# A change to a kernel

A Trainium2 kernel in raw Bass. Each change is traced through the code before it is run; then its result is given, and at the end why.

## The inputs

The reference program's inputs, by name, type and shape:

~~~text
L0_attn_x: float32 [8, 512, 128]
L0_attn_input_norm_w: float32 [128]
L0_attn_ffn_norm_w: float32 [128]
L0_attn_in_proj_W: float32 [128, 512]
L0_attn_conv_W: float32 [4, 1, 256]
L0_attn_conv_b: float32 [256]
L0_attn_dt_W: float32 [256, 256]
L0_attn_dt_b: float32 [256]
L0_attn_B_W: float32 [256, 64]
L0_attn_C_W: float32 [256, 64]
L0_attn_A_log: float32 [64]
L0_attn_out_proj_W: float32 [256, 128]
L0_attn_gate_W: float32 [128, 256]
L0_attn_up_W: float32 [128, 256]
L0_attn_down_W: float32 [256, 128]
L0_ffn_k0: bool [256, 512]
L0_ffn_k1: bool [512, 512]
L0_ffn_k2: bool [512, 128]
L0_ffn_s0: float32 []
L0_ffn_s1: float32 []
L0_ffn_s2: float32 []
~~~

## The kernel

This version passes the check below. Parts that the changes do not touch are left out, as marked.

~~~python
from contextlib import ExitStack
import concourse.bass as bass
from concourse import mybir
F32 = mybir.dt.float32
BF16 = mybir.dt.bfloat16
U8 = mybir.dt.uint8
ALU = mybir.AluOpType
ACT = mybir.ActivationFunctionType
P = 128
EPS = 1e-5
DT_MIN, DT_MAX = 0.001, 0.1
def mamba_and_binary_mlp_block(nc: bass.Bass, x, norm_w, ffn_w, in_w, conv_w, conv_b, dt_w, dt_b, b_w, c_w,
                               a_log, out_w, gate_w, up_w, down_w, k0, k1, k2, s0, s1, s2, out):
    B, T, D = x.shape
    E = in_w.shape[1] // 2
    N = a_log.shape[0]
    I = gate_w.shape[1]
    H1, H2 = k0.shape[1], k1.shape[1]
    EH = E // P
    IH = I // P
    NJ = T // P
    NP = 3
    Q = B // 2
    TAPS = conv_w.shape[0]
    PAD_L = (TAPS - 1) // 2
    TPAD = T + TAPS - 1
    assert D == P and 2 * N == P and T % P == 0
    TC = 16
    NC = T // TC
    HALF = B // 2
    HQ = Q // 2
    HROW = P // 2
    UROWS = NP * NP * HALF
    assert UROWS <= HROW
    QE = Q * E
    SELF = QE // 2
    RING = 4
    STEPS = 2 * TC
    LAG = 3
    TS = 4
    NDEC = 3
    NACC = 3
    BTS = STEPS // TS
    CYCLE = 3
    assert TS == NJ and CYCLE * BTS % NDEC == 0 and CYCLE * STEPS % NACC == 0
    TG = STEPS
    NG = T // TG
    BODIES = T // STEPS
    GT = TG // TC
    GTOK = GT * P
    u_stage = nc.dram_tensor("u_stage", (2, NP, HALF, T, E), BF16, kind="Internal").ap()
    dt_stage = nc.dram_tensor("dt_stage", (2, T // TS, Q, TS, E), F32, kind="Internal").ap()
    b_stage = nc.dram_tensor("b_stage", (NP, B, T, 2 * N), BF16, kind="Internal").ap()
    with ExitStack() as ctx:
        def sb(name, shape, dt=F32):
            return ctx.enter_context(nc.sbuf_tensor(name, shape, dt))
        def sem(name):
            return ctx.enter_context(nc.semaphore(name))
        ps = ctx.enter_context(nc.psum_tensor("ps", [P, 8, 512], F32))
        ident = sb("ident", [P, P])
        zero_w = sb("zero_w", [P, P])
        mhalf = sb("mhalf", [P, NJ])
        w_out = sb("w_out", [P, EH, D])
        w_gate = sb("w_gate", [P, I])
        w_up = sb("w_up", [P, I])
        w_down = sb("w_down", [P, IH, D])
# ... lines 67 to 87 left out
        def settle(eng):
            eng.wait_ge(weights, NWEIGHTS)
        def wait_all(eng, waits):
            settle(eng)
            for s, v in waits:
                if not (isinstance(v, int) and v <= 0):
                    eng.wait_ge(s, v)
        c1 = ctx.enter_context(ExitStack())
        x_tok = c1.enter_context(nc.sbuf_tensor("x_tok", [P, B, NJ, D], F32))
        w_in = c1.enter_context(nc.sbuf_tensor("w_in", [P, 2 * E], F32))
        w_tap = c1.enter_context(nc.sbuf_tensor("w_tap", [P, TAPS, E], F32))
        w_dt = c1.enter_context(nc.sbuf_tensor("w_dt", [P, EH, E], F32))
        cb_raw = c1.enter_context(nc.sbuf_tensor("cb_raw", [P, EH, 2, N], F32))
        w_cb = c1.enter_context(nc.sbuf_tensor("w_cb", [P, EH, 2, P], F32))
        dtb_bc = c1.enter_context(nc.sbuf_tensor("dtb_bc", [P, E], F32))
        with ExitStack() as c0:
            conv_bc = c0.enter_context(nc.sbuf_tensor("conv_bc", [P, TAPS, E], F32))
            with nc.Block() as block:
# ... lines 106 to 110 left out
                loads = [
# ... lines 112 to 115 left out
                    (w_out[:], out_w.rearrange("(h p) d -> p h d", p=P)),
                    (w_gate[:], gate_w), (w_up[:], up_w), (w_down[:], down_w.rearrange("(h p) d -> p h d", p=P)),
                    (fw_col[:], ffn_w.unsqueeze(1)),
                    (a_col[0:P:2, 0:1], a_log.unsqueeze(1)), (a_col[1:P:2, 0:1], a_log.unsqueeze(1)),
# ... lines 120 to 122 left out
                NFIRST = 16 * len(first_loads)
                NWEIGHTS = 16 * len(loads)
# ... lines 125 to 127 left out
                def _(sp):
                    sp.dma_start(x_rows[:, 0:2], tokens_in[:, 0:2]).then_inc(x_first_loaded, 16)
                    for dst, src in first_loads:
                        sp.dma_start(dst, src, allow_slow_non_contiguous=True).then_inc(first_weights, 16)
                @block.gpsimd
                def _(pool):
                    nc.gpsimd.memset(ident[:], 0.0).then_inc(const_zero, 1)
                    nc.gpsimd.memset(zero_w[:], 0.0)
                    nc.gpsimd.memset(mhalf[:], -0.5)
                    nc.gpsimd.memset(eps_t[:], EPS)
                    nc.gpsimd.memset(inv_d[:], 1.0 / D)
                    pool.wait_ge(const_zero, 1)
                    nc.gpsimd.affine_select(out=ident[:], in_=ident[:], compare_op=ALU.not_equal, fill=1.0, base=0,
                                            pattern=[[-1, P]], channel_multiplier=1).then_inc(const_done, 1)
                @block.vector
                def _(dve):
                    dve.wait_ge(first_weights, NFIRST)
                    for k in range(TAPS):
                        tap = nc.vector.tensor_tensor(w_tap[:, k, :], w_in[:, 0:E], conv_bc[:, k, :], ALU.mult)
                    tap.then_inc(taps_ready, 1)
        with c1:
            def pb(name, shape, dt=F32):
                return c1.enter_context(nc.sbuf_tensor(name, shape, dt))
# ... lines 151 to 169 left out
            S = {n: sem(n) for n in names.split()}
            STORES = 3
            def batches(eng, slot, filling=None):
                def run(q, bb):
                    def at(stage, d):
                        sq, sbb = q + (bb + d) // 2, (bb + d) % 2
                        if not isinstance(q, int) or 0 <= sq * 2 + sbb < B:
                            stage(sq, sbb)
                    slot(at)
# ... lines 179 to 187 left out
            def after(eng, name, n, per=1, back=0):
                if isinstance(n, int) and n - back < 0:
                    return
                eng.wait_ge(S[name], (n - back + 1) * per)
            NRM, BT, XC, DTT, CB, XCT = 0, 1, 2, 4, 6, 6
            with nc.Block() as block:
                @block.sync
                def _(sp):
                    for dst, src in loads:
                        sp.dma_start(dst, src, allow_slow_non_contiguous=True).then_inc(weights, 16)
                    sp.dma_start(x_rows[:, 2:B], tokens_in[:, 2:B]).then_inc(x_rest_loaded, 16)
                    def store(q, bb):
# ... lines 200 to 220 left out
                def _(pool):
# ... lines 222 to 241 left out
                    def log_err(q, bb):
                        n = q * 2 + bb
                        after(pool, "p_ready", n)
                        after(pool, "dt0_ready", n, back=1)
                        nc.gpsimd.tensor_tensor(soft[:, 2], soft[:, 2], soft[:, 1], ALU.subtract
                                                ).then_inc(S["log_err_ready"], 1)
                    def first_rest(q, bb):
                        n = q * 2 + bb
                        after(pool, "u_hi_ready", n)
                        after(pool, "u_split", n, back=1)
                        nc.gpsimd.tensor_tensor(u_rest[:], u_tok[:], u_parts[:, bb, 0], ALU.subtract
                                                ).then_inc(S["u_r1_ready"], 1)
                    def second_rest(q, bb):
                        n = q * 2 + bb
                        after(pool, "u_mid_ready", n)
                        nc.gpsimd.tensor_tensor(u_parts[:, bb, 2], u_rest[:], u_parts[:, bb, 1], ALU.subtract
                                                ).then_inc(S["u_split"], 1)
                    def slot(at):
                        at(norms, 1)
                        at(first_rest, -2)
                        at(log_err, -1)
                        at(second_rest, -2)
                    def prepare_scan():
                        pool.wait_ge(weights, NWEIGHTS)
                        for bb in range(2):
                            for kind in range(2):
                                m = nc.gpsimd.tensor_copy(w_cb[:, :, bb, (bb + kind) % 2:P:2], cb_raw[:, :, kind])
                        m.then_inc(S["cb_placed"], 1)
                        nc.gpsimd.memset(b_rows[:, 0], 0.0)
                    batches(pool, slot, prepare_scan)
                @block.tensor
                def _(pe):
                    pe.wait_ge(const_done, 1)
                    pe.wait_ge(taps_ready, 1)
                    def transpose_normed(q, bb):
                        n = q * 2 + bb
                        after(pe, "normed_ready", n)
                        after(pe, "z_ready", n, back=1)
                        for j in range(NJ):
                            m = nc.tensor.transpose(ps[:, NRM, j * P:(j + 1) * P], normed[:, bb, j], ident[:])
                        m.then_inc(S["normed_t_ready"], 1)
                    def project(q, bb):
# ... lines 284 to 286 left out
                        for h in range(EH):
                            for k in range(TAPS):
                                m = nc.tensor.matmul(ps[:, XC + h, :], w_tap[:, k, h * P:(h + 1) * P],
                                                     n_feat[:, bb, k:k + T], start=(k == 0), stop=(k == TAPS - 1))
                            m.then_inc(S["xc_proj_ready"], 1)
                        after(pe, "b_copied", n, back=1)
                        for h in range(EH):
                            m = nc.tensor.matmul(ps[:, NRM + h, :], w_in[:, E + h * P:E + (h + 1) * P],
                                                 n_feat[:, bb, PAD_L:PAD_L + T], start=True, stop=True)
                        m.then_inc(S["z_proj_ready"], 1)
                    def dt_products(q, bb):
                        n = q * 2 + bb
                        if isinstance(n, int) and n == 0:
                            pe.wait_ge(weights, NWEIGHTS)
                        after(pe, "xc_ready", n)
                        after(pe, "v_ready", n, back=1)
                        for j in range(NJ):
                            for h in range(EH):
                                m = nc.tensor.matmul(ps[:, DTT + j // 2, (j % 2) * E:(j % 2 + 1) * E],
                                                     xc_feat[:, bb, h, j:T:NJ], w_dt[:, h, :],
                                                     start=(h == 0), stop=(h == EH - 1))
                        m.then_inc(S["tok_proj_ready"], 1)
                    def bc_products(q, bb):
# ... lines 310 to 313 left out
                        for h in range(EH):
                            m = nc.tensor.matmul(ps[:, CB, :], w_cb[:, h, bb, :], xc_feat[:, bb, h, :],
                                                 start=(h == 0), stop=(h == EH - 1))
                        m.then_inc(S["c_proj_ready"], 1)
                        after(pe, "z_ready", n)
                        after(pe, "c_ready", n)
                        for j in range(NJ):
                            m = nc.tensor.transpose(
                                ps[:, BT, j * P:(j + 1) * P],
                                cb_feat[:, bb, bass.ds(q, 1), j:T:NJ].rearrange("n o t -> n (o t)"), ident[:])
                        m.then_inc(S["b_proj_ready"], 1)
                        for j in range(NJ):
                            for h in range(EH):
                                m = nc.tensor.transpose(
                                    ps[:, XCT + j // 2, (j % 2) * E + h * P:(j % 2) * E + (h + 1) * P],
                                    xc_feat[:, bb, h, j:T:NJ], ident[:])
                        m.then_inc(S["xc_t_ready"], 1)
                    def slot(at):
                        at(dt_products, -1)
                        at(transpose_normed, 0)
                        at(bc_products, -1)
                        at(project, 0)
# ... lines 336 to 340 left out
                    def normed_to_sbuf(q, bb):
                        n = q * 2 + bb
                        after(act, "normed_t_ready", n)
                        after(act, "z_proj_ready", n, back=2)
                        nc.scalar.activation(
                            n_feat[:, bb, PAD_L:PAD_L + T].rearrange("d (p j) -> d p j", j=NJ),
                            ps[:, NRM, :].rearrange("d (j p) -> d p j", j=NJ), ACT.Copy, scale=nw_col[:, 0:1]
                        ).then_inc(S["n_feat_ready"], 1)
                    def silus(q, bb):
                        n = q * 2 + bb
                        after(act, "xc_t_ready", n, back=2)
                        for h in range(EH):
                            act.wait_ge(S["xc_proj_ready"], n * EH + h + 1)
                            m = nc.scalar.activation(xc_feat[:, bb, h, :], ps[:, XC + h, :], ACT.Silu,
                                                     bias=cb_col[:, h:h + 1])
                        m.then_inc(S["xc_ready"], 1)
                        after(act, "z_proj_ready", n)
                        m = nc.scalar.activation(silu_z[:, :, bass.ds(n, 1), :].rearrange("p h o t -> p h (o t)"),
                                                 ps[:, NRM:NRM + EH, :], ACT.Silu)
                        m.then_inc(S["z_ready"], 1)
                    def c_to_sbuf(q, bb):
                        n = q * 2 + bb
                        after(act, "c_proj_ready", n)
                        nc.scalar.copy(cb_feat[:, bb, bass.ds(q, 1), :].rearrange("p o t -> p (o t)"),
                                       ps[:, CB, :]).then_inc(S["c_ready"], 1)
                    def dt_exp(q, bb):
                        n = q * 2 + bb
                        after(act, "v_ready", n)
                        nc.scalar.activation(soft[:, 0], soft[:, 0], ACT.Exp).then_inc(S["exp_ready"], 1)
                    def dt_log(q, bb):
                        n = q * 2 + bb
                        after(act, "p_ready", n)
                        nc.scalar.activation(soft[:, 0], soft[:, 1], ACT.Ln, bias=1.0).then_inc(S["ln_ready"], 1)
                    def first_parts(q, bb):
                        n = q * 2 + bb
                        if not (isinstance(q, int) and q == 0):
                            act.wait_ge(S[f"parts_stored{bb}"], q * (16 * STORES))
                        for kind, tok, parts, ready in (("u", u_tok, u_parts, "u_ready"),
                                                        ("b", b_tok, b_parts, "b_copied")):
                            after(act, ready, n)
                            nc.scalar.copy(half(kind, parts, bb, 0), tok[:]).then_inc(S[kind + "_hi_ready"], 1)
                    def half(kind, parts, bb, i):
                        return parts[:, bb, i, :, bb:P:2] if kind == "b" else parts[:, bb, i]
                    def second_parts(q, bb):
                        n = q * 2 + bb
                        for kind, rest, parts in (("u", u_rest, u_parts), ("b", b_rest, b_parts)):
                            after(act, kind + "_r1_ready", n)
                            nc.scalar.copy(half(kind, parts, bb, 1), rest[:]).then_inc(S[kind + "_mid_ready"], 1)
                    def slot(at):
                        at(first_parts, -2)
                        at(normed_to_sbuf, 0)
                        at(c_to_sbuf, -1)
                        at(dt_exp, -1)
                        at(second_parts, -2)
                        at(dt_log, -1)
                        at(silus, 0)
                    batches(act, slot)
                @block.vector
                def _(dve):
# ... lines 400 to 413 left out
                    def token_tile(n, j):
                        return x_tok[:, bass.ds(n, 1), j].rearrange("p o d -> p (o d)")
                    def normalize(q, bb):
                        n = q * 2 + bb
                        after(dve, "rms_ready", n)
                        after(dve, "normed_t_ready", n, back=2)
                        for j in range(NJ):
                            m = nc.vector.tensor_scalar(normed[:, bb, j], token_tile(n, j), mean_var[:, bb, j, 0:1],
                                                        nrm[:, 5, j:j + 1], ALU.subtract, ALU.mult)
                        m.then_inc(S["normed_ready"], 1)
                    def dt_bias(q, bb):
                        n = q * 2 + bb
                        after(dve, "tok_proj_ready", n)
                        if isinstance(n, int) and n == 0:
                            dve.wait_ge(weights, NWEIGHTS)
                        after(dve, "dt0_ready", n, back=1)
                        nc.vector.tensor_tensor(soft[:, 0],
                                                ps[:, DTT:DTT + 2, :].rearrange("p a (c e) -> p (a c) e", c=2),
                                                dtb_bc[:].unsqueeze(1).broadcast_to([P, NJ, E]), ALU.add
                                                ).then_inc(S["v_ready"], 1)
                    def b_to_sbuf(q, bb):
                        n = q * 2 + bb
                        after(dve, "b_proj_ready", n)
                        after(dve, "b_r1_ready", n, back=1)
                        nc.vector.tensor_copy(b_tok[:], ps[:, BT, :].rearrange("p (j n) -> p j n", j=NJ)[:, :, 1 - bb:P:2]
                                              ).then_inc(S["b_copied"], 1)
                    def exp_to_p(q, bb):
                        n = q * 2 + bb
                        after(dve, "exp_ready", n)
                        after(dve, "log_err_ready", n, back=1)
                        nc.vector.tensor_scalar(soft[:, 1], soft[:, 0], 1.0, None, ALU.min).then_inc(S["w1_step"], 1)
                        dve.wait_ge(S["w1_step"], n + 1)
                        nc.vector.tensor_scalar(soft[:, 2], soft[:, 1], 1.0, -1.0, ALU.add, ALU.add
                                                ).then_inc(S["p_ready"], 1)
# ... lines 448 to 465 left out
                    def first_rests(q, bb):
                        n = q * 2 + bb
                        after(dve, "b_hi_ready", n)
                        after(dve, "b_split", n, back=1)
                        nc.vector.tensor_tensor(b_rest[:], b_tok[:], b_parts[:, bb, 0, :, bb:P:2], ALU.subtract
                                                ).then_inc(S["b_r1_ready"], 1)
                    def second_rests(q, bb):
                        n = q * 2 + bb
                        after(dve, "b_mid_ready", n)
                        nc.vector.tensor_tensor(b_parts[:, bb, 2, :, bb:P:2], b_rest[:],
                                                b_parts[:, bb, 1, :, bb:P:2], ALU.subtract
                                                ).then_inc(S["b_split"], 1)
                    def slot(at):
                        at(moments, 1)
                        at(first_rests, -2)
                        at(dt_bias, -1)
                        at(normalize, 1)
                        at(b_to_sbuf, -1)
                        at(exp_to_p, -1)
                        at(second_rests, -2)
                        at(dt_and_u, -1)
                    def prepare_scan():
                        dve.wait_ge(const_done, 1)
                        for bb in range(2):
                            nc.vector.tensor_reduce(parity[:, bb:bb + 1], ident[:, bb:P:2], mybir.AxisListType.X, ALU.add)
                        nc.vector.memset(c_cols[:], 0.0)
                        nc.vector.memset(b_rows[:, 1], 0.0)
                    batches(dve, slot, prepare_scan)
        with ExitStack() as c2:
            def pb(name, shape, dt=F32):
                return c2.enter_context(nc.sbuf_tensor(name, shape, dt))
# ... lines 497 to 534 left out
            G = {n: sem(n) for n in names.split()}
            K_STATS, K_MOMENTS, K_RSTD_SUM, K_RSTD, K_SHIFT, K_XN, K_XN_T, K_XN_FEAT = -7, -6, -5, -4, -2, 0, 2, 3
            K_Y_T, K_GATED, K_OUT, K_X1, K_SQUARE, K_RRMS_SUM, K_RRMS, K_BASE, K_N2 = 6, (7, 8), 9, 11, 12, 13, 15, 18, 17
            K_N2_T, K_N2_FEAT = 19, 20
            K_GATE, K_GATE_TANH, K_SILU, K_UP, K_HID = 22, 24, (25, 26), (30, 32), 33
            K_H1, K_H1_RELU = (7, 11), ((9, 10), (13,))
            K_H2, K_H2_RELU = (14, 24), ((22, 23), (32,))
            K_LAST, K_RESULT = 33, 38
            H2_STEPS, LAST_STEPS = 8, 5
            def finish_groups(finish, i, k):
                if not (isinstance(i, int) and i < 2):
                    finish(i - 2, STEPS + k)
                if not (isinstance(i, int) and i < 1):
                    finish(i - 1, k)
                if not (isinstance(i, int) and i >= NG):
                    finish(i, k - STEPS)
            def finish_last(finish):
                for k in range(STEPS):
                    finish_groups(finish, BODIES, k)
                for k in range(STEPS, K_RESULT + 1):
                    finish(NG - 1, k)
            def after(eng, name, g, per=1, back=0):
                if isinstance(g, int) and g - back < 0:
                    return
                eng.wait_ge(G[name], (g - back + 1) * per)
            def columns(ap, part, steps):
                n = ap.shape[-1] // len(steps)
                return ap[:, part * n:(part + 1) * n]
            def share(items, part, parts):
                return items[part * len(items) // parts:(part + 1) * len(items) // parts]
# ... lines 565 to 575 left out
            contracted = sem("contracted")
            y_kept = sem("y_kept")
            c_placed = sem("c_placed")
            SELFP, FA, ACCP, YP, FB = 0, 2, 3, 6, 7
            LOADS = 2
            def chunks(eng, body):
                for i in range(3):
                    for k in range(STEPS):
                        body(i, k, i, 0)
                with eng.Fori(1, (BODIES - 1) // CYCLE) as r:
                    for m in range(CYCLE):
                        for k in range(STEPS):
                            body(r * CYCLE + m, k, m, r)
                for k in range(STEPS):
                    body(BODIES - 1, k, (BODIES - 1) % CYCLE, (BODIES - 1) // CYCLE)
            def acc_bank(m, k):
                return ACCP + (m * STEPS + k) % NACC
            def dec_slot(m, k):
                return (m * BTS + k // TS) % NDEC
            def dec_loads(m, r, k):
                return r * (CYCLE * BTS // NDEC) + (m * BTS + k // TS) // NDEC + 1
            def known(t):
                return isinstance(t, int)
            def wait_step(eng, s, t):
                if known(t) and t < 0:
                    return
                eng.wait_ge(s, t + 1)
            with nc.Block() as block:
                @block.sync
                def _(sp):
                    def load_dt(c, slot, waits):
                        wait_all(sp, waits)
                        for bb in range(2):
                            sp.dma_start(decay[bb:P:2, slot].rearrange("n q t e -> n (q t e)"),
                                         dt_stage[bb, bass.ds(c, 1)].rearrange("c q t e -> c (q t e)")
                                         .broadcast_to([N, Q * TS * E])
                                         ).then_inc(dt_loaded[slot], 16)
                    def load_u(t, cb, waits):
                        wait_all(sp, waits)
                        for f in range(2):
                            r0 = f * HROW
                            sp.dma_start(moving[r0:r0 + UROWS, cb].rearrange("r t e -> r (t e)"),
                                         u_stage[f, :, :, bass.ds(t, TC), :].rearrange("i b t e -> (i b) (t e)")
                                         .unsqueeze(0).broadcast_to([NP, NP * HALF, TC * E])
                                         ).then_inc(chunk_loaded[cb], 16)
                    def load_b(t, cb, batch):
                        for b in batch:
                            r0 = (b // HALF) * HROW
                            sp.dma_start(b_rows[r0 + b % HALF:r0 + UROWS:HALF, cb, (b // 2) % HQ]
                                         .rearrange("r t n -> r (t n)"),
                                         b_stage[:, b, bass.ds(t, TC), :].rearrange("j t n -> j (t n)")
                                         .unsqueeze(1).broadcast_to([NP, NP, TC * P])
                                         ).then_inc(b_loaded[cb], 16)
                    load_dt(0, 0, [])
                    load_u(0, 0, [])
                    load_b(0, 0, range(B))
                    load_dt(1, 1, [])
                    load_dt(2, 2, [])
                    load_u(TC, 1, [])
                    load_b(TC, 1, range(B))
                    for dst, src in ((k0_raw, k0), (k1_raw, k1), (k2_raw, k2)):
                        sp.dma_start(dst[:], src.rearrange("(h p) f -> p h f", p=P)).then_inc(bin_loaded, 16)
                    def load_tokens(g):
                        if not (known(g) and g == 0):
                            wait_all(sp, [(G["f_base"], g)])
                        for j in range(GT):
                            sp.dma_start(x_in[:, j, :], x[:, bass.ds(g * TG + j * TC, TC), :]
                                         ).then_inc(G["f_x_loaded"], 16)
                    def store(g):
                        wait_all(sp, [(G["f_result"], g + 1)])
                        for j in range(GT):
                            sp.dma_start(out[:, bass.ds(g * TG + j * TC, TC), :], result[:, j, :]
                                         ).then_inc(G["f_stored"], 16)
                    def body(i, m, last=False):
                        t0 = i * STEPS
                        def next_dt(kc, waiting=True):
                            if last and kc + 2 >= BTS:
                                return
                            used = t0 + kc * TS
                            load_dt(i * BTS + kc + 2, (m * BTS + kc + 2) % NDEC,
                                    [(self_state[1], used)] if waiting else [])
                        first = known(i) and i == 0
                        if not first:
                            load_u(t0 + TC, 1, [(acc_state, t0 + 1)])
                            load_b(t0 + TC, 1, range(0, 2))
                        next_dt(1)
                        if not first:
                            load_b(t0 + TC, 1, range(2, 5))
                        if not (known(i) and i < 2):
                            store(i - 2)
                        wait_all(sp, [(self_state[1], t0 + 2 * TS)])
                        if not first:
                            load_b(t0 + TC, 1, range(5, B))
                        next_dt(2, False)
                        next_dt(3)
                        next_dt(4)
                        if not last:
                            load_u(t0 + STEPS, 0, [(acc_state, t0 + TC + 1)])
                            load_b(t0 + STEPS, 0, range(0, 2))
                        next_dt(5)
                        load_tokens(i)
                        if not last:
                            load_b(t0 + STEPS, 0, range(2, 5))
                        next_dt(6)
                        if not last:
                            load_b(t0 + STEPS, 0, range(5, B))
                        next_dt(7)
                        next_dt(8)
                    for i in range(3):
                        body(i, i)
                    with sp.Fori(1, (BODIES - 1) // CYCLE) as r:
                        for m in range(CYCLE):
                            body(r * CYCLE + m, m)
                    body(BODIES - 1, (BODIES - 1) % CYCLE, True)
                    store(NG - 2)
                    store(NG - 1)
                    sp.wait_ge(G["f_stored"], 16 * GT * NG)
                @block.gpsimd
                def _(pool):
                    def decay_self(i, k, m):
                        t = i * STEPS + k
                        if k % 2 == 0:
                            pool.wait_ge(decay_ready, i * (STEPS // 2) + k // 2 + 1)
                        if known(t) and t == 0:
                            pool.wait_ge(start_zeroed, 1)
                        for p in range(HQ):
                            wait_step(pool, self_state[p], t - 1)
                            nc.gpsimd.tensor_tensor(decayed[:, p], decay[:, dec_slot(m, k), p, k % TS, :],
                                                    state[:, (k - 1) % RING, p * E:(p + 1) * E], ALU.mult
                                                    ).then_inc(self_decayed[p], 1)
                    def finish(g, k):
                        if k == K_RSTD_SUM:
                            after(pool, "f_mv_ready", g)
                            after(pool, "f_xn_ready", g, back=1)
                            nc.gpsimd.tensor_tensor(f_nrm[:, 0], f_mv[:, :, 1], eps_t[:, 0:GT], ALU.add
                                                    ).then_inc(G["f_rstd_sum"], 1)
                        if k == K_RSTD:
                            after(pool, "f_rstd_sum", g)
                            nc.gpsimd.tensor_tensor(f_nrm[:, 1], f_nrm[:, 0], mhalf[:, 0:GT], ALU.pow
                                                    ).then_inc(G["f_rstd_ready"], 1)
                        if k == K_RRMS_SUM:
                            after(pool, "f_sumsq_ready", g)
                            after(pool, "f_n2_ready", g, back=1)
                            nc.gpsimd.tensor_tensor(f_nrm[:, 2], sumsq[:], inv_d[:, 0:GT], ALU.mult
                                                    ).then_inc(G["f_mean_square"], 1)
                            after(pool, "f_mean_square", g)
                            nc.gpsimd.tensor_tensor(f_nrm[:, 2], f_nrm[:, 2], eps_t[:, 0:GT], ALU.add
                                                    ).then_inc(G["f_rrms_sum"], 1)
                        if k == K_RRMS:
                            after(pool, "f_rrms_sum", g)
                            nc.gpsimd.tensor_tensor(f_nrm[:, 3], f_nrm[:, 2], mhalf[:, 0:GT], ALU.pow
                                                    ).then_inc(G["f_rrms_ready"], 1)
                        if k == K_BASE:
                            after(pool, "f_x1_ready", g)
                            after(pool, "f_result", g, back=1)
                            nc.gpsimd.tensor_tensor(base[:], x_in[:], x1[:], ALU.add).then_inc(G["f_base"], 1)
                    def step(i, k, m, r):
                        decay_self(i, k, m)
                        finish_groups(finish, i, k)
                    chunks(pool, step)
                    finish_last(finish)
                @block.tensor
                def _(pe):
                    for f in range(NACC):
                        for h in range(2):
                            m = nc.tensor.matmul(ps[:, ACCP + f, h * E:(h + 1) * E], zero_w[:, :], w_gate[:, 0:E],
                                                 start=(h == 0), stop=(h == 1), skip_group_check=True)
                    m.then_inc(acc_state, 1)
                    def rows(f):
                        return slice(f * HROW, f * HROW + UROWS)
                    def acc_matmul(m, k, p):
                        cb, kk = (k // TC) % 2, k % TC
                        return nc.tensor.matmul(ps[:, acc_bank(m, k), p * E:(p + 1) * E],
                                                b_rows[rows(1), cb, p, kk, :], moving[rows(1), cb, kk, :],
                                                start=False, stop=False, skip_group_check=True)
                    def self_matmul(k, p):
                        cb, kk = (k // TC) % 2, k % TC
                        return nc.tensor.matmul(ps[:, SELFP + k % 2, p * E:(p + 1) * E], b_rows[rows(0), cb, p, kk, :],
                                                moving[rows(0), cb, kk, :], start=True, stop=True)
                    def wait_chunk(i, k):
                        cb, kk = (k // TC) % 2, k % TC
                        if kk == 0:
                            pe.wait_ge(chunk_loaded[cb], (i + k // STEPS + 1) * (16 * LOADS))
                            pe.wait_ge(b_loaded[cb], (i + k // STEPS + 1) * (16 * B))
                    def self_first():
                        wait_chunk(0, 0)
                        for p in range(HQ):
                            m = self_matmul(0, p)
                        m.then_inc(self_input, 1)
                    def products(i, k, m):
                        t = i * STEPS + k
                        ahead = not (known(t) and t + 1 >= T)
                        if ahead:
                            wait_chunk(i, k + 1)
                            wait_step(pe, self_state[1], t - 1)
                        wait_step(pe, acc_decayed, t)
                        for p in range(HQ):
                            acc = acc_matmul(m, k, p)
                            if p == HQ - 1:
                                acc.then_inc(acc_state, 1)
                            if ahead:
                                own = self_matmul(k + 1, p)
                                if p == HQ - 1:
                                    own.then_inc(self_input, 1)
                    def contract(i, k):
                        t = i * STEPS + k
                        if known(t) and t < 0:
                            return
                        cb, kk = (k // TC) % 2, k % TC
                        if kk == 0:
                            chunk = i * 2 + k // TC
                            pe.wait_ge(c_placed, chunk + 1)
                            if not (known(chunk) and chunk < 1):
                                pe.wait_ge(y_kept, chunk)
                        wait_step(pe, self_state[1], t)
                        wait_step(pe, acc_copied, t)
                        for q in range(Q):
                            m = nc.tensor.matmul(ps[q * 32:(q + 1) * 32, YP, 0:E],
                                                 c_cols[:, cb, q, kk * 2 * TC:(kk + 1) * 2 * TC],
                                                 state[:, k % RING, q * E:(q + 1) * E],
                                                 start=(kk == 0), stop=(kk == TC - 1))
                        m.then_inc(contracted, 1)
                    def step(i, k, m, r):
                        if known(i) and i == 0 and k == 0:
                            self_first()
                        products(i, k, m)
                        contract(i, k - LAG)
                        finish_groups(finish, i, k)
                    def finish(g, k):
                        if k == K_XN_T:
                            after(pe, "f_xn_ready", g)
                            after(pe, "f_hid_ready", g, back=1)
                            for j in range(GT):
                                m = nc.tensor.transpose(ps[:, FA, j * P:(j + 1) * P], xn[:, j], ident[:])
                            m.then_inc(G["f_xn_t_ready"], 1)
                        if k == K_Y_T:
                            pe.wait_ge(y_kept, (g + 1) * GT)
                            after(pe, "f_xn_feat_ready", g)
                            for h in range(EH):
                                for j in range(GT):
                                    m = nc.tensor.transpose(ps[:, FA, (h * GT + j) * P:(h * GT + j + 1) * P],
                                                            y_tok[:, j, h * P:(h + 1) * P], ident[:])
                            m.then_inc(G["f_y_t_ready"], 1)
                        j = k - K_OUT
                        if 0 <= j < GT:
                            if j == 0:
                                after(pe, "f_gated_ready", g)
                            for h in range(EH):
                                m = nc.tensor.matmul(ps[:, FA, j * P:(j + 1) * P], gated[:, h, j * P:(j + 1) * P],
                                                     w_out[:, h, :], start=(h == 0), stop=(h == EH - 1))
                            if j == GT - 1:
                                m.then_inc(G["f_proj_ready"], 1)
                        for r in range(2):
                            c = k - K_H1[r]
                            if 0 <= c < 2:
                                if c == 0 and r == 0 and known(g) and g == 0:
                                    pe.wait_ge(bin_ready, 3)
                                if c == 0 and r == 0:
                                    after(pe, "f_xn_feat_ready", g)
                                    after(pe, "f_result", g, back=1)
                                elif c == 0:
                                    pe.wait_ge(G["f_h1_ready"], g * 2 + r)
                                f = (2 * r + c) * P
                                m = nc.tensor.matmul(ps[:, FB, c * GTOK:(c + 1) * GTOK], w0[:, f:f + P], xn_feat[:],
                                                     start=True, stop=True)
                                if c == 1:
                                    m.then_inc(G["f_h1_proj"], 1)
                        if k == K_N2_T:
                            after(pe, "f_n2_ready", g)
                            for j in range(GT):
                                m = nc.tensor.transpose(ps[:, FA, j * P:(j + 1) * P], n2[:, j], ident[:])
                            m.then_inc(G["f_n2_t_ready"], 1)
                        h = k - K_GATE
                        if 0 <= h < IH:
                            if h == 0:
                                after(pe, "f_n2_feat_ready", g)
                            m = nc.tensor.matmul(ps[:, FA, h * GTOK:(h + 1) * GTOK], w_gate[:, h * P:(h + 1) * P],
                                                 n2_feat[:], start=True, stop=True)
                            if h == IH - 1:
                                m.then_inc(G["f_gate_ready"], 1)
                        if k in K_UP:
                            h = K_UP.index(k)
                            if h == 0:
                                after(pe, "f_silu_ready", g)
                            m = nc.tensor.matmul(ps[:, FA, h * GTOK:(h + 1) * GTOK], w_up[:, h * P:(h + 1) * P],
                                                 n2_feat[:], start=True, stop=True)
                            if h == IH - 1:
                                m.then_inc(G["f_up_ready"], 1)
                        for r in range(2):
                            part = k - K_H2[r]
                            if 0 <= part < H2_STEPS:
                                if part == 0 and r == 0:
                                    after(pe, "f_h1_ready", g, per=2)
                                elif part == 0:
                                    pe.wait_ge(G["f_h2_ready"], g * 2 + r)
                                for c, n in share([(c, n) for c in range(2) for n in range(H1 // P)], part, H2_STEPS):
                                    f = (2 * r + c) * P
                                    m = nc.tensor.matmul(ps[:, FB, c * GTOK:(c + 1) * GTOK], w1[:, n, f:f + P],
                                                         h1[:, n, :], start=(n == 0), stop=(n == H1 // P - 1))
                                if part == H2_STEPS - 1:
                                    m.then_inc(G["f_h2_proj"], 1)
                        part = k - K_LAST
                        if 0 <= part < LAST_STEPS:
                            if part == 0:
                                after(pe, "f_h2_ready", g, per=2)
                            if part == 1:
                                after(pe, "f_hid_ready", g)
                            terms = ([(h2[:, c], w2[:, c, :]) for c in range(H2 // P)]
                                     + [(gate[:, h], w_down[:, h, :]) for h in range(IH)])
                            for j, c in share([(j, c) for j in range(GT) for c in range(len(terms))], part, LAST_STEPS):
                                m = nc.tensor.matmul(ps[:, FB, j * P:(j + 1) * P], terms[c][0][:, j * P:(j + 1) * P],
                                                     terms[c][1], start=(c == 0), stop=(c == len(terms) - 1))
                            if part == LAST_STEPS - 1:
                                m.then_inc(G["f_sum_ready"], 1)
                    chunks(pe, step)
                    for k in range(LAG):
                        contract(BODIES - 1, STEPS - LAG + k)
                    finish_last(finish)
                @block.scalar
                def _(act):
                    act.wait_ge(weights, NWEIGHTS)
                    nc.scalar.activation(a_col[:, 1:2], a_col[:, 0:1], ACT.Exp).then_inc(a_exp, 1)
                    act.wait_ge(a_exp, 1)
                    nc.scalar.mul(a_col[:, 2:3], a_col[:, 1:2], -1.0).then_inc(a_ready, 1)
                    act.wait_ge(a_ready, 1)
                    def exp_decay(i, k, m, r):
                        t = i * STEPS + k
                        if known(t) and t >= T:
                            return
                        slot, ts = dec_slot(m, k), k % TS
                        if ts == 0:
                            act.wait_ge(dt_loaded[slot], dec_loads(m, r, k) * (16 * 2))
                        pair = decay[:, slot, :, ts:ts + 2, :].rearrange("p q t e -> p q (t e)")
                        nc.scalar.activation(pair, pair, ACT.Exp, scale=a_col[:, 2:3]).then_inc(decay_ready, 1)
                    def place_c(chunk, cb):
                        for bb in range(2):
                            m = nc.scalar.mul(
                                c_cols[:, cb, :, bb * TC:bb * TC + (TC - 1) * (2 * TC + 1) + 1:2 * TC + 1],
                                cb_feat[:, bb, :, bass.ds(chunk * TC, TC)], parity[:, bb:bb + 1])
                        m.then_inc(c_placed, 1)
                    def copy_state(i, k, m):
                        t = i * STEPS + k
                        if known(t) and t < 0:
                            return
                        act.wait_ge(acc_state, t + 2)
                        if not (known(t) and t == T - 1):
                            wait_step(act, acc_decayed, t + 1)
                        wait_step(act, contracted, t - RING)
                        nc.scalar.copy(state[:, k % RING, SELF:QE], ps[:, acc_bank(m, k), :]).then_inc(acc_copied, 1)
                    def step(i, k, m, r):
                        if known(i) and i == 0 and k == 0:
                            exp_decay(0, 0, 0, 0)
                        if k % 2 == 0:
                            exp_decay(i, k + 2, m, r)
                            copy_state(i, k - 2, m)
                            copy_state(i, k - 1, m)
                        if known(i) and i == 0 and k == 4:
                            place_c(1, 1)
                        chunk = i * 2 + k // TC
                        if k % TC == LAG + 8 and not (known(i) and i == 0 and k < TC or known(chunk) and chunk == NC - 1):
                            place_c(chunk + 1, (k // TC + 1) % 2)
                        finish_groups(finish, i, k)
                    def finish(g, k):
                        if k == K_XN:
                            after(act, "f_shift_ready", g)
                            act.wait_ge(G["f_x_loaded"], (g + 1) * (16 * GT))
                            after(act, "f_x1_ready", g, back=1)
                            for j in range(GT):
                                m = nc.scalar.activation(xn[:, j], x_in[:, j], ACT.Identity, bias=f_nrm[:, 4, j:j + 1],
                                                         scale=f_nrm[:, 1, j:j + 1])
                            m.then_inc(G["f_xn_ready"], 1)
                        if k == K_N2:
                            after(act, "f_rrms_ready", g)
                            after(act, "f_n2_t_ready", g, back=1)
                            for j in range(GT):
                                m = nc.scalar.activation(n2[:, j], x1[:, j], ACT.Copy, scale=f_nrm[:, 3, j:j + 1])
                            m.then_inc(G["f_n2_ready"], 1)
                        if k == K_SQUARE:
                            after(act, "f_x1_ready", g)
                            after(act, "f_rrms_ready", g, back=1)
                            for j in range(GT):
                                m = nc.scalar.activation(square[:, j], x1[:, j], ACT.Square, accum_out=sumsq[:, j:j + 1])
                            m.then_inc(G["f_sumsq_ready"], 1)
                        if k == K_GATE_TANH:
                            after(act, "f_gate_ready", g)
                            after(act, "f_sum_ready", g, back=1)
                            nc.scalar.activation(gate[:].rearrange("p h t -> p (h t)"), ps[:, FA, :], ACT.Tanh,
                                                 scale=0.5).then_inc(G["f_gate_tanh_ready"], 1)
                    place_c(0, 0)
                    chunks(act, step)
                    copy_state(BODIES - 1, STEPS - 2, (BODIES - 1) % CYCLE)
                    copy_state(BODIES - 1, STEPS - 1, (BODIES - 1) % CYCLE)
                    finish_last(finish)
                @block.vector
                def _(dve):
                    nc.vector.memset(state[:, RING - 1, 0:SELF], 0.0).then_inc(start_zeroed, 1)
                    def step(i, k, m, r):
                        t = i * STEPS + k
                        if k % 2 == 0:
                            dve.wait_ge(decay_ready, i * (STEPS // 2) + k // 2 + 1)
                        dve.wait_ge(acc_state, t + 1)
                        wait_step(dve, acc_copied, t - NACC)
                        nc.vector.tensor_tensor(ps[:, acc_bank(m, k), :].rearrange("p (q e) -> p q e", q=HQ),
                                                decay[:, dec_slot(m, k), HQ:Q, k % TS, :],
                                                ps[:, acc_bank(m, k - 1), :].rearrange("p (q e) -> p q e", q=HQ), ALU.mult
                                                ).then_inc(acc_decayed, 1)
                        chunk = i * 2 + k // TC
                        if k % TC == LAG and not (known(t) and t < TC):
                            keep_y(chunk - 1, i + k // TC - 1, (k // TC + 1) % 2)
                        wait_step(dve, self_input, t)
                        wait_step(dve, contracted, t - RING)
                        for p in range(Q // 2):
                            wait_step(dve, self_decayed[p], t)
                            nc.vector.tensor_tensor(state[:, k % RING, p * E:(p + 1) * E], decayed[:, p],
                                                    ps[:, SELFP + k % 2, p * E:(p + 1) * E], ALU.add
                                                    ).then_inc(self_state[p], 1)
                        if known(i) and i == 0:
                            binary_weights(k)
                        finish_groups(finish, i, k)
                    def binary_weights(k):
                        if k == 10:
                            dve.wait_ge(weights, NWEIGHTS)
                            nc.vector.tensor_scalar(s_fold[:], s_col[:, 1:3], 2.0, None, ALU.mult).then_inc(bin_step, 1)
                        if k == 12:
                            dve.wait_ge(bin_loaded, 16 * 3)
                            nc.vector.tensor_tensor(w0[:], k0_raw[:, 0, :], k0_raw[:, 1, :], ALU.subtract).then_inc(bin_step, 1)
                        if k == 14:
                            nc.vector.tensor_scalar(w2[:], k2_raw[:], 2.0, -1.0, ALU.mult, ALU.add).then_inc(bin_step, 1)
                        if k == 16:
# ... lines 1005 to 1010 left out
                    def keep_y(chunk, g, cb):
                        dve.wait_ge(contracted, (chunk + 1) * TC)
                        after(dve, "f_y_t_ready", g, back=1)
                        nc.vector.tensor_copy(y_tok[:, cb], ps[:, YP, 0:E]).then_inc(y_kept, 1)
                    def finish(g, k):
                        if k == K_STATS:
# ... lines 1017 to 1106 left out
_INS = ["L0_attn_x", "L0_attn_input_norm_w", "L0_attn_ffn_norm_w", "L0_attn_in_proj_W", "L0_attn_conv_W",
# ... lines 1108 to 1110 left out
def kernel(**inputs):
# ... lines 1112 to 1114 left out
    from concourse.bass_utils import run_bass_kernel_spmd as _run
    nc = _bacc.Bacc("TRN2", target_bir_lowering=False, num_devices=1)
    arrays, args = {}, []
    for name in _INS:
# ... lines 1119 to 1122 left out
        args.append(nc.dram_tensor(f"in_{name}_dram", a.shape, _mybir.dt.from_np(a.dtype), kind="ExternalInput").ap())
    shape = tuple(inputs["L0_attn_x"].shape)
    args.append(nc.dram_tensor("out_0_dram", shape, _mybir.dt.from_np(_np.dtype("float32")), kind="ExternalOutput").ap())
# ... lines 1126 to 1129 left out
~~~

## The check

Each version is built for the chip and then run in the instruction-level simulator with its race detector on. The run must end, and the outputs must be finite and agree with the reference within bounds. A version can fail by a data race, a semaphore race, a deadlock, NaN or inf, wrong values, a read of memory that it has not written, or a refusal by the build. The simulator fills memory that was never written with NaN and refuses most reads of bytes that still belong to an earlier tile.

## Change 1, to the kernel above

~~~diff
--- before.py
+++ after.py
@@ -795,12 +795,17 @@
                                                  state[:, k % RING, q * E:(q + 1) * E],
                                                  start=(kk == 0), stop=(kk == TC - 1))
                         m.then_inc(contracted, 1)
+                    def keep_clock():
+                        nc.tensor.matmul(ps[:, YP, E:E + P], ident[:], w_gate[:, 0:P], start=False, stop=False,
+                                         skip_group_check=True)
                     def step(i, k, m, r):
                         if known(i) and i == 0 and k == 0:
                             self_first()
                         products(i, k, m)
                         contract(i, k - LAG)
                         finish_groups(finish, i, k)
+                        if k % TC != LAG - 1:
+                            keep_clock()
                     def finish(g, k):
                         if k == K_XN_T:
                             after(pe, "f_xn_ready", g)
~~~

### Trace

1. The diff, hunk by hunk.
- It adds `keep_clock()`: one TensorE matmul into `ps[:, YP, E:E + P]` (bank 6, all 128 partitions). The operands are `ident[:]` and `w_gate[:, 0:P]`, with `start=False, stop=False, skip_group_check=True`. It has no wait and no increment.
- In the TensorE `step`, it calls `keep_clock()` after `finish_groups` whenever `k % TC != LAG - 1`, that is for every k in 0..31 except 2 and 18.

2. Shapes. The output is [128, 128] fp32 and both operands are [128, 128] fp32 in SBUF. Phase 1 writes `(j % 2) * E:(j % 2 + 1) * E` into one 512-column bank, and the scan writes `h * E:(h + 1) * E` for h in 0..1, so E is at most 256; `E = in_w.shape[1] // 2` with `L0_attn_in_proj_W` of [128, 512] gives E = 256. Columns 256..383 lie inside bank 6, which is legal for TensorE. The operands have the same kind as those of the zeroing matmul, which reads `w_gate[:, 0:E]`.

3. Who writes the operands?
- `ident` is written by GpSimd in the first block, and TensorE waited `const_done` in phase 1.
- `w_gate` comes with `loads`, and TensorE waited `weights >= NWEIGHTS` in `dt_products` at n = 0.

Both are written before the first read.

4. Who else touches bank 6 in the scan block?
- `contract` writes `ps[q*32:(q+1)*32, YP, 0:E]` on TensorE.
- `keep_y` reads `ps[:, YP, 0:E]` on VectorE, all 128 partitions.

The columns are disjoint from 256..383. The Trainium skill, page "PSUM — Partial Sum Buffer", states that two engines on the same bank and quadrant collide even at disjoint columns. So every `keep_clock` needs ordering against every `keep_y`.

5. Is `keep_y(c)` after the earlier `keep_clock` calls? It waits `contracted >= (c + 1) * 16`. For c = 0, the last contract is t = 15, issued at TensorE step k = 18 (k − LAG = 15), and it brings `contracted` to 16. The `keep_clock` calls at k = 0, 1 and 3..17 are issued before that matmul. The same page says matmuls start and complete in program order, so the increment on `m.then_inc(contracted, 1)` covers them. That side is ordered.

6. Are the later `keep_clock` calls after `keep_y(c)`?
- k = 18 is skipped, since 18 % 16 = 2.
- At k = 19, `contract(i, 16)` has kk = 0 and chunk = 1, and executes `pe.wait_ge(y_kept, 1)` before its matmuls. `keep_clock` follows in the same step, behind that wait. `y_kept` is incremented on the copy itself.

The window is therefore empty for c = 0.

7. Body boundary, i = 1.
- At k = 0, 1, 2, `contract(1, -3..-1)` has kk = 13, 14, 15, and t = 29..31.
- `contracted` reaches 32 at k = 2, where `keep_clock` is skipped. The calls at k = 0 and 1 precede that contract.
- At k = 3, kk = 0 and chunk = 2, so TensorE waits `y_kept >= 2`. VectorE issues `keep_y(1)` at its k = 3.

Inside `Fori`, k remains a Python integer, so the skip works there too. The wait is emitted because `chunk` is not known. Middle trips follow the same pattern.

8. First and last trips.
- For i = 0, k = 0 and 1 run `keep_clock` before any `keep_y` exists. The phase 1 readers of bank 6 belong to an earlier block.
- In the last body, the call at k = 31 precedes the trailing three `contract` calls, which bring `contracted` to T.
- The final `keep_y` call is in lines left out. The printed function waits `(chunk + 1) * TC` = T for the last chunk, and `finish_last` calls only `finish`, so no `keep_clock` follows.

9. Does `start=False` spoil the y accumulation? A matmul without the start flag clears no written-bits and sets them only on columns 256..383. The group in columns 0..255 keeps its bits. `skip_group_check=True` covers interleaving with the open group. In the other direction, `contract` with kk = 0 clears the bank's bits per quadrant, so the next `keep_clock` overwrites its own columns. Nobody reads those columns.

10. Does the first `keep_clock` add onto unwritten bytes? At i = 0, k = 0 and 1, no start has yet hit bank 6 in this block. Phase 1 wrote it, because CB = XCT = 6. `ps[:, CB, :]` was written over all 512 columns, and the transposes covered `(j % 2) * E + h * P` for j = 0, 1. `ps` is one tensor for the whole kernel, so the bytes are written and finite. The result is either added or overwritten, and at most 15 additions of `w_gate` occur before the next clear, so it stays finite.

11. Neighbours on TensorE. `acc_matmul` and `self_matmul` use row tiles at partitions 64 and 0 but write banks 3–5 and 0–1. The `contract` matmuls are column tiles over the full 128 rows. `keep_clock` also uses all 128 rows, so no two row tiles share bank 6. No wait is added or removed, so semaphore counts stay the same and no new cycle arises.

12. Weighing. No fault was found. The riskiest new access is the write to bank 6 against the read in `keep_y`. It is closed on one side by `dve.wait_ge(contracted, (chunk + 1) * TC)`. It is closed on the other by the skip at `k % TC == LAG - 1` together with `pe.wait_ge(y_kept, chunk)`. The version is expected to pass.

Verdict before the run: it passes the check (chance of passing: 85 in 100).

### Result

The version passed the check. It also gave the right result on a Trainium2 chip.

## Why change 1 passed

A near version failed with a data race:

~~~text
PsumBankConflict: PSUM bank conflict (core 0): DVE READ(ps) and the earlier PE WRITE(ps) both use PSUM bank 6, partitions 0-31, and nothing orders them: the earlier instruction is PE instruction #455 and engine DVE is only synchronized with PE instructions through #454.
Prior Instruction I-4084 :  PE Matmult out=[dt.float32@ps_set+3328:[[4096, 128], [1, 128]]] in=[dt.float32@w_gate_set:[[256, 128], [1, 128]], dt.float32@ident_set:[[128, 128], [1, 128]]] start_tensor_calc=False stop_tensor_calc=False tile_size=(128, 128) tile_position=(0, 0) 
[cut]
~~~

From that version to this one:

~~~diff
--- before.py
+++ after.py
@@ -805,5 +805,6 @@
                         contract(i, k - LAG)
                         finish_groups(finish, i, k)
-                        keep_clock()
+                        if k % TC != LAG - 1:
+                            keep_clock()
                     def finish(g, k):
                         if k == K_XN_T:
~~~

The deciding rule is in the Trainium skill, page "PSUM — Partial Sum Buffer": two engines on one bank and quadrant collide even at disjoint columns. `keep_clock` writes columns 256..383 of bank 6 and `keep_y` reads `ps[:, YP, 0:E]`, so each write must be ordered with the copy.

`keep_y` starts after `dve.wait_ge(contracted, (chunk + 1) * TC)`. That count arrives with `contract(i, k - LAG)` at k = 18, and at k = 2 from the second body on. TensorE next waits for the copy one step later, in `pe.wait_ge(y_kept, chunk)`. A bank 6 write between those two points is unordered. `if k % TC != LAG - 1` removes those calls; it also drops the one at k = 2 of the first body, where no copy is pending. `contract` itself is safe, because its first matmul of a chunk stands behind the `y_kept` wait.

The near version lacks the condition. I-4084 reads `w_gate_set` and `ident_set` and writes at offset 3328 = 6 × 512 + 256, so it is `keep_clock`. VectorE is synchronized through #454, likely the matmul that carries `contracted`, and #455 directly follows it. The reader is likely the copy in `keep_y`. The message agrees with the skill page. This version also ran correctly on a chip; the near version on a chip is not run.

The trace in hindsight. Steps 4 to 7 decided it: they took the collision by bank, not by column, and closed the window with the skip at k = 2 and 18 plus `pe.wait_ge(y_kept, chunk)`. The offset 3328 confirms E = 256, which step 2 inferred. Several steps rested on unprinted lines. Step 3 needed `batches` to reach `dt_products` with an integer n = 0. Step 8 relied on the last `keep_y` call and on ordering between blocks. Steps 4 and 9 listed the readers of bank 6 without VectorE's `finish`. Step 11 assumed the shape of `c_cols`. The pass shows no race, NaN or unwritten read from these in the simulator.

To carry over. When a filler matmul is added into spare columns of a PSUM bank that another engine reads, check at every step that it is issued either before the matmul whose increment releases the reader or after TensorE's wait on the reader's completion. Disjoint columns do not protect it.
